# A change to a kernel

A Trainium2 kernel in raw Bass. Each change is traced through the code before it is run; then its result is given, and at the end why.

## The inputs

From the reference program:

~~~python
kernel_name = 'mk_adaln_attn_ffn_d1_seqx_r8_23c13e'
~~~

The reference program's inputs, by name, type and shape:

~~~text
x: float32 [32, 32, 256]
cond_2048: float32 [32, 256]
L0_cond_ada_w: float32 [256, 1536]
L0_cond_ada_b: float32 [1536]
L0_cond_qkv_w: float32 [256, 6144]
L0_cond_qkv_b: float32 [6144]
L0_cond_out_w: float32 [2048, 256]
L0_cond_out_b: float32 [256]
L0_cond_ffn_w1: float32 [256, 1024]
L0_cond_ffn_b1: float32 [1024]
L0_cond_ffn_w2: float32 [1024, 256]
L0_cond_ffn_b2: float32 [256]
L0_attn_Wz: float32 [256, 256]
L0_attn_bz: float32 [256]
L0_attn_Wn: float32 [256, 256]
L0_attn_bn: float32 [256]
L0_cond2_coupling: float32 [256, 256]
L0_cond2_bias: float32 [256]
L0_ffn_Wr: float32 [16, 256]
L0_ffn_br: float32 [16]
L0_ffn_W1: float32 [1024, 256]
L0_ffn_W2: float32 [256, 1024]
~~~

## The kernel

This version passes the check below. Parts that the changes do not touch are left out, as marked.

~~~python
from contextlib import ExitStack
import concourse.bass as bass
from concourse import mybir
ALU = mybir.AluOpType
ACT = mybir.ActivationFunctionType
F32 = mybir.dt.float32
F16 = mybir.dt.float16
BF16 = mybir.dt.bfloat16
AX_X = mybir.AxisListType.X
P = 128
B, T, D = 32, 32, 256
N = B * T
KB = D // P
H, DH = 16, 128
QUAD = 4
NQUAD = H // QUAD
HALF = N // 2
NH = N // HALF
G = N // P
NB4 = P // T
MLP = 4 * D
MB = MLP // P
# ... lines 23 to 25 left out
DT, EPSILON, ALPHA, BETA, CLAMP = 0.01, 0.08, 0.7, 0.8, 20.0
UNROLL = 4
STAGE_H = (0.5 * DT, 0.5 * DT, DT, DT / 6.0)
BIG = 3.0e38
PSHIFT = ALPHA / BETA
def recovery_rows():
    rows = [[1.0, 0.0, 0.0, 0.0, 0.0]]
    def slope(s):
        row = [-EPSILON * BETA * c for c in rows[s]]
        row[s + 1] += EPSILON
        return row
    for s in range(3):
        rows.append([a + STAGE_H[s] * b for a, b in zip(rows[0], slope(s))])
    rows.append([(-a + b + 2.0 * c + d) / 3.0 + STAGE_H[3] * e for a, b, c, d, e in zip(*rows, slope(3))])
# ... lines 40 to 42 left out
for _name, _n in (("ada_b", 12), ("q_b", H), ("k_b", H), ("v_b", H), ("out_b", KB), ("ffn_b1", MB), ("ffn_b2", KB),
# ... lines 44 to 54 left out
CSCALE = 64.0
SPLIT_ORDER = [("qk", 0), ("v", 0), ("v", 1), ("qk", 1), ("qk", 2), ("o", 0), ("o", 1), ("qk", 3)]
WSCALE = 16.0
def build(nc, xT, condT, ada_w, vecs, br, wqk, wv, wo, ffn_w1, ffn_w2, wzT, wnT, coupT, wrT, w1T, w2T, out):
    with ExitStack() as ctx:
        def sb(name, shape, dt=F32):
            return ctx.enter_context(nc.sbuf_tensor(name, shape, dt))
        def sem(name):
            return ctx.enter_context(nc.semaphore(name))
        bank = [ctx.enter_context(nc.psum_tensor(f"bank{i}", [P, 512], F32)) for i in range(NBANK)]
        score = ctx.enter_context(nc.psum_tensor("score", [P, 2, 512], F32))
        spare = ctx.enter_context(nc.psum_tensor("spare", [P, 512], F32))
        x_sb = sb("x_sb", [P, KB, N])
        cond_sb = sb("cond_sb", [P, KB, B])
        adaw_sb = sb("adaw_sb", [P, KB, 6 * D])
# ... lines 70 to 75 left out
        f2_sb = sb("f2_sb", [P, MB, D])
# ... lines 77 to 83 left out
        w2_sb = sb("w2_sb", [P, MB, D])
        ones = sb("ones", [P, P])
        ident = sb("ident", [P, P], BF16)
        ada = sb("ada", [P, 6, KB, B])
        centred = sb("centred", [P, KB, HALF])
        square = sb("square", [P, KB, HALF])
# ... lines 90 to 94 left out
        x1 = sb("x1", [P, KB, N])
# ... lines 96 to 98 left out
        hid = big[:, :].rearrange("p (m n) -> p m n", m=MB)
        hid_of = big[:, :].rearrange("p (s m n) -> p s m n", s=G, m=MB)
        ao_sb = sb("ao_sb", [P, QUAD, N])
        ao_pair = ao_sb[:].rearrange("p j n -> p (j n)").bitcast(F16).rearrange("p (j c n) -> p j c n", j=QUAD, c=2)
        x1_pair = x1[:].rearrange("p k n -> p (k n)").bitcast(F16).rearrange("p (c k n) -> p c k n", c=2, k=KB)
        pairs_sb = adaw_sb[:].rearrange("p k n -> p (k n)").bitcast(F16)
# ... lines 105 to 117 left out
        acc = sb("acc", [P, KB, N])
# ... lines 119 to 124 left out
        nneg = square[:, 0]
# ... lines 126 to 128 left out
        zb = square[:, 1]
        f1_pair = wqk_sb[:].rearrange("p j k w d -> p (j k w d)").bitcast(F16).rearrange("p (c n) -> p c n", c=2)
        f2_parts = (wv_sb[:].rearrange("p k n -> p (k n)").bitcast(F16), wo_sb[:].rearrange("p j n -> p (j n)").bitcast(F16))
        w1_pair = f2_sb[:].rearrange("p m n -> p (m n)").bitcast(F16).rearrange("p (c n) -> p c n", c=2)
        w2_pair = f1_sb[:].rearrange("p k n -> p (k n)").bitcast(F16).rearrange("p (c n) -> p c n", c=2)
        masked_pair = big[:, :].bitcast(F16).rearrange("p (s m c n) -> p s m c n", s=G, m=MB, c=2)
        hid_pair = big[:, :].bitcast(F16).rearrange("p (m c n) -> p m c n", m=MB, c=2)
        gelu_of = (npos[:], za[:])
        centred_of = ((centred[:, 0], centred[:, 1]), (nn_[:], tn[:]))
        square_of = ((square[:, 0], square[:, 1]), (npos[:], za[:]))
        drive = sb("drive", [P, KB, N])
# ... lines 140 to 152 stand in the diff
        sq = sb("sq", [P, KB * B])
        cub = sb("cub", [P, KB * B])
# ... lines 155 to 161 stand in the diff
        top8 = sb("top8", [P, G, 8])
        lgr = sb("lgr", [P, G, NBLK + TOPK])
        mask = sb("mask", [P, G, NBLK], BF16)
        maskx = ao_sb[:].rearrange("p j n -> p (j n)").bitcast(BF16).rearrange("p (g n) -> p g n", g=G)
        osb = x1
        def v_(name, j=None):
            a, b = VEC[name]
            return vec[:, a:b] if j is None else vec[:, a + j:a + j + 1]
        x_loaded = [sem(f"x_loaded{h}") for h in range(NH)]
        small_loaded = sem("small_loaded")
# ... lines 172 to 184 left out
        dve_step = sem("dve_step")
        pool_step = sem("pool_step")
        act_step = sem("act_step")
# ... lines 188 to 212 left out
        x3_ready = sem("x3_ready")
        gate_in = sem("gate_in")
        z_used = sem("z_used")
        drive_high = sem("drive_high")
        drive_low = sem("drive_low")
        eye_ready = sem("eye_ready")
        tn_ready = sem("tn_ready")
        q_ready = sem("q_ready")
        clip_ready = sem("clip_ready")
# ... lines 222 to 228 stand in the diff
        coupled = sem("coupled")
        p_ready = sem("p_ready")
        logits_ready = sem("logits_ready")
        chosen = sem("chosen")
        mask_ready = sem("mask_ready")
        act_mask_ready = sem("act_mask_ready")
        maskb_ready = sem("maskb_ready")
        hidden_ready = sem("hidden_ready")
        masked = sem("masked")
        masked_high_ready = sem("masked_high_ready")
        gelu_ready = sem("gelu_ready")
        h_ready = sem("h_ready")
        out_ready = sem("out_ready")
        stored = sem("stored")
        AFTER = NQUAD * USES_PER_PASS
        USE_F1 = [AFTER, AFTER + MB + KB]
        USE_GRU = [AFTER + 2 * MB + KB, AFTER + 2 * (MB + KB) + 2 * KB]
# ... lines 246 to 255 stand in the diff
            return start * (USES_PER_PASS // NBANK) + use // NBANK + 1
        NPAR = USES_PER_PASS // NBANK
        NSPLIT = len(SPLIT_ORDER)
        def split_arrays(kind, part):
            if kind == "qk":
                return wqk_sb[:, part].rearrange("p k w d -> p (k w d)"), wqk_pair[:, part % 2]
            if kind == "v":
                return wv_sb[:, part], wv_pair[:, :, part]
            o = slice(part * QUAD // 2, (part + 1) * QUAD // 2)
# ... lines 265 to 273 left out
        class Own:
            def __init__(self, eng, semaphore):
                self.eng, self.sem, self.n, self.base = eng, semaphore, 0, 0
            def step(self, ins):
                ins.then_inc(self.sem, 1)
                self.n += 1
            def wait(self):
                self.eng.wait_ge(self.sem, self.base + self.n)
# ... lines 282 to 288 left out
        def var_bank(n):
            return spare[:] if n % NH == 0 else score[:, 0]
# ... lines 291 to 294 left out
        def mask_bank(n):
            return (spare[:], score[:, 0], score[:, 1])[n % 3]
        s8 = score[:].rearrange("p a (g s) -> p (a g) s", g=4)
        block = ctx.enter_context(nc.Block())
        @block.sync
        def _(sp):
# ... lines 301 to 307 left out
            for dst, src in ((br_sb, br), (f1_sb, ffn_w1), (f2_sb, ffn_w2), (wz_sb, wzT), (wn_sb, wnT),
                             (coup_sb, coupT), (wr_sb, wrT), (w1_sb, w1T), (w2_sb, w2T)):
                sp.dma_start(dst[:], src).then_inc(late_loaded, 16)
            with sp.Fori(0, NQUAD - 1) as i:
                for t, (kind, part) in enumerate(SPLIT_ORDER):
# ... lines 313 to 315 left out
                    if kind == "qk":
                        sp.dma_start(wqk_sb[:, part],
                                     wqk[bass.ds(i * QUAD + QUAD + part, 1)].rearrange("a p k w d -> (a p) k w d")
                                     ).then_inc(qk_loaded[part], 16)
                    elif kind == "v":
                        sp.dma_start(wv_sb[:], wv[bass.ds(i + 1, 1)].rearrange("a p k n -> (a p) k n")
                                     ).then_inc(v_loaded, 16)
                    else:
                        sp.dma_start(wo_sb[:], wo[:, bass.ds(i * QUAD + QUAD, QUAD)]).then_inc(o_loaded, 16)
# ... lines 325 to 333 left out
        def _(pool):
# ... lines 335 to 338 left out
            nc.gpsimd.affine_select(out=ident[:], in_=ident[:], compare_op=ALU.not_equal, fill=1.0, base=0,
# ... lines 340 to 344 left out
            nc.gpsimd.affine_select(out=scaled_eye[:], in_=scaled_eye[:], compare_op=ALU.not_equal, fill=CSCALE, base=0,
                                    pattern=[[-1, P]], channel_multiplier=1).then_inc(eye_ready, 1)
            nc.gpsimd.drain().then_inc(ptx_cleared, 1)
            with pool.Fori(0, NQUAD) as i:
                def scale(t):
# ... lines 350 to 353 left out
                    nc.gpsimd.tensor_tensor(w, w, wscale[:], ALU.mult).then_inc(scaled_ready, 1)
                def split(t):
                    w, pair = split_arrays(*SPLIT_ORDER[t])
                    pool.wait_ge(w_high_ready, i * NSPLIT + t + 1)
                    nc.gpsimd.tensor_tensor(pair[:, 1], w, pair[:, 0], ALU.subtract).then_inc(split_ready, 1)
                def place_low(j):
                    for q in range(NB4):
                        s = slice(q * T, (q + 1) * T)
                        pool.wait_ge(high_placed, i * (QUAD * NB4) + NB4 * j + q + 1)
                        nc.gpsimd.tensor_tensor(ptx[s, 1, :, s], pt[s], ptx[s, 0, :, s], ALU.subtract
# ... lines 364 to 378 left out
            for parts in (range(0, 8), range(8, 16)):
                for t in parts:
                    w, _, _ = mlp_arrays(t)
                    nc.gpsimd.tensor_tensor(w, w, wscale[:], ALU.mult).then_inc(mlp_scaled, 1)
                for t in parts:
                    w, high_part, low_part = mlp_arrays(t)
                    pool.wait_ge(mlp_high_ready, t + 1)
                    nc.gpsimd.tensor_tensor(low_part, w, high_part, ALU.subtract).then_inc(mlp_split, 1)
            pool.wait_ge(mlp_split, 16)
        @block.scalar
        def _(act):
            own = Own(act, act_step)
            act.dma_start(cond_sb[:], condT).then_inc(small_loaded, 16)
            act.dma_start(adaw_sb[:], ada_w).then_inc(small_loaded, 16)
# ... lines 393 to 406 left out
            def x1_high(n):
                h = n % NH
                for k in range(KB):
                    s = slice(h * HALF, (h + 1) * HALF)
                    act.wait_ge(normed, n * KB + k + 1)
                    nc.scalar.activation(x1_pair[:, 0, k, s], drive[:, k, s], ACT.Copy).then_inc(x1_high_ready, 1)
# ... lines 413 to 423 left out
            with act.Fori(0, NQUAD) as i:
                def high(use, dst, bias=None):
                    act.wait_ge(full[bank_of(use)], i * NPAR + count_of(use))
                    src = bank[bank_of(use)][:]
                    if bias is None:
                        ins = nc.scalar.activation(dst, src, ACT.Copy)
                    else:
                        ins = nc.scalar.activation(dst, src, ACT.Identity, bias=bias)
                    ins.then_inc(high_ready, 1)
# ... lines 433 to 441 left out
                def weights_high(t):
                    w, pair = split_arrays(*SPLIT_ORDER[t])
                    act.wait_ge(scaled_ready, i * NSPLIT + t + 1)
                    nc.scalar.activation(pair[:, 0], w, ACT.Copy).then_inc(w_high_ready, 1)
# ... lines 446 to 448 left out
                def copy_scores(j):
                    act.wait_ge(scores_ready, i * QUAD + j + 1)
                    for q in range(NB4):
                        s = slice(q * T, (q + 1) * T)
                        nc.scalar.activation(sraw[s], s8[s, :, s], ACT.Copy).then_inc(scores_copied, 1)
                def place_high(j):
                    act.wait_ge(pt_ready, i * QUAD + j + 1)
                    for q in range(NB4):
                        s = slice(q * T, (q + 1) * T)
                        nc.scalar.activation(ptx[s, 0, :, s], pt[s], ACT.Copy).then_inc(high_placed, 1)
# ... lines 459 to 504 left out
            def mlp_high(t):
                w, high_part, _ = mlp_arrays(t)
                act.wait_ge(mlp_scaled, t + 1)
                nc.scalar.activation(high_part, w, ACT.Copy).then_inc(mlp_high_ready, 1)
# ... lines 509 to 520 left out
            for h in range(NH):
                for m in range(MB):
                    n = h * MB + m
# ... lines 524 to 530 left out
                    nc.scalar.activation(hid_pair[:, m, 0, h * HALF:(h + 1) * HALF], gelu_of[n % 2], ACT.Copy
# ... lines 532 to 535 left out
            def drive_bias(n):
                h, ob = n // KB, n % KB
                nb = B // NH
                act.wait_ge(z_used, n + 1)
                nc.scalar.activation(drive_pair[:, 0, :, ob * B + h * nb:ob * B + (h + 1) * nb],
# ... lines 541 to 547 left out
                        act.wait_ge(z_used, n - 1)
                    empty(use, tz_of[n % 2], ACT.Tanh, bias=hb[:, ob:ob + 1], scale=0.5)
                    empty(use + 1, nn_of[n % 2], ACT.Identity, bias=v_("bn", ob))
                    if n:
                        drive_bias(n - 1)
                    act.wait_ge(gate_in, n + 1)
                    nc.scalar.activation(tn[:], nneg, ACT.Tanh, scale=0.5).then_inc(tn_ready, 1)
                    n += 1
            drive_bias(n - 1)
            ROWS = recovery_rows()
# ... lines 558 to 592 stand in the diff
                    if n in GELU_AT:
                        half = GELU_AT.index(n)
# ... lines 595 to 603 stand in the diff
                                     ACT.Gelu, scale=1.0 / WSCALE).then_inc(gelu_ready, 1)
            act.wait_ge(chosen, 1)
            for g in ACT_EXPANDS:
                nc.scalar.activation(*mask_of(g), ACT.Copy).then_inc(act_mask_ready, 1)
            last_gelu(0)
            for h, (places, groups) in enumerate(LAST):
                for m in range(MB):
                    n = h * MB + m
                    act.wait_ge(masked, n + 1)
                    nc.scalar.activation(masked_pair[:, places, m, 0], gelu_of[n % 2].rearrange("p (g n) -> p g n", n=P),
                                         ACT.Copy).then_inc(masked_high_ready, 1)
                    if n == 2:
                        last_gelu(1)
                    if n in ACT_EXPANDS_LATE:
                        nc.scalar.activation(*mask_of(ACT_EXPANDS_LATE[n]), ACT.Copy).then_inc(act_mask_ready, 1)
        @block.tensor
        def _(pe):
# ... lines 621 to 624 left out
            def sum3(dst, operands, start=True, stop=True):
                for n, (a, b) in enumerate(operands):
                    mm(dst, a[:, 0], b[:, 0], start and n == 0, False)
                    mm(dst, a[:, 0], b[:, 1], False, False)
                    last = mm(dst, a[:, 1], b[:, 0], False, stop and n == len(operands) - 1)
                return last
            def mean_of(src, n):
                h = n % NH
                for k in range(KB):
                    last = mm(score[:, h], ones[:], src[:, k, h * HALF:(h + 1) * HALF], k == 0, k == KB - 1)
                last.then_inc(mean_ready, 1)
            def var_of(n):
                for k in range(KB):
                    pe.wait_ge(square_ready, n * KB + k + 1)
                    last = mm(var_bank(n), ones[:], square_of[n % NH][k], k == 0, k == KB - 1)
                last.then_inc(var_ready, 1)
# ... lines 641 to 647 left out
            for c in range(6 * KB):
                for k in range(KB):
                    last = mm(bank[0][:, c * B:(c + 1) * B], adaw_sb[:, k, c * P:(c + 1) * P], cond_sb[:, k],
                              k == 0, k == KB - 1)
            last.then_inc(ada_summed, 1)
            pe.wait_ge(x1_ready, NH)
            with pe.Fori(0, NQUAD) as i:
# ... lines 655 to 668 left out
                def scores(j):
# ... lines 670 to 673 left out
                    for g in range(G):
                        q, k = (qk_sb[:, j % 2, w, :, g * P:(g + 1) * P] for w in range(2))
                        last = parts3(score[:, g // 4, (g % 4) * P:(g % 4 + 1) * P], q, k)
                    last.then_inc(scores_ready, 1)
# ... lines 678 to 685 left out
                def mix(j):
# ... lines 687 to 690 left out
                    for h in range(NH):
                        use = USE_PV[j] + h
                        dst = fill(use)
                        for g in range(4 * h, 4 * h + 4):
                            last = parts3(dst[:, (g % 4) * P:(g % 4 + 1) * P], v_sb[:, g, :, j * DH:(j + 1) * DH],
                                          ptx[:, :, g])
                        last.then_inc(full[bank_of(use)], 1)
                def out_project(pair, c, js):
# ... lines 699 to 708 left out
                    last = sum3(dst[:], [(wo_pair[:, :, j, ob * P:(ob + 1) * P], ao_pair[:, j, :, h * HALF:(h + 1) * HALF])
                                         for j in js], first, end)
                    if end:
                        last.then_inc(full[bank_of(use)], 1)
# ... lines 713 to 740 left out
            def product(use, weights, rhs, nk):
                dst = fill(use)
                for k in range(nk):
                    last = mm(dst[:], weights(k), rhs(k), k == 0, k == nk - 1)
                last.then_inc(full[bank_of(use)], 1)
# ... lines 746 to 751 left out
            def hidden_layer(h):
# ... lines 753 to 756 left out
                for m in range(MB):
# ... lines 758 to 760 left out
            def output_layer(h):
# ... lines 762 to 764 left out
                for m in range(MB):
                    pe.wait_ge(hid_low_ready, h * MB + m + 1)
                    for ob in range(KB):
# ... lines 768 to 771 left out
                        last = mm(dst[ob][:], f2_parts[1][:, s], hi, False, m == MB - 1)
                        if m == MB - 1:
                            last.then_inc(full[bank_of(USE_F2[h] + ob)], 1)
# ... lines 775 to 786 left out
            def hidden(part):
                m, k, c = part // 6, part % 6 // 3, part % 3
                w = w1_pair[:, c // 2, k * MLP + m * P:k * MLP + (m + 1) * P]
                return mm(bank[m // 4][:, m % 4 * P:(m % 4 + 1) * P], w, (q_low if c == 1 else q_high)[:, k],
                          part % 6 == 0, part % 6 == 5)
            def logits(q, k):
                return mm(spare[:, 0:NBLK], q[:, k], wr_sb[:, k], k == 0, k == KB - 1)
# ... lines 794 to 796 left out
            with pe.Fori(0, T // UNROLL) as i:
                for n in range(4 * UNROLL):
                    dst = score[:, n % 2]
                    for c in range(2):
                        mm(dst[:, 0:KB * B], scaled_eye[:],
                           drive_pair[:, c, bass.ds(i * UNROLL + n // 4, 1)].rearrange("p a n -> p (a n)"), c == 0, False,
                           skip_group_check=True)
                    pe.wait_ge(th16_ready, i * (4 * UNROLL) + n + 1)
                    for parts, src, ready in ((coup_parts, th16, None), (coup_parts[0:1], thlo, lo_ready)):
                        if ready is not None:
                            pe.wait_ge(ready, i * (4 * UNROLL) + n + 1)
                        for part in parts:
                            for ob in range(KB):
                                for k in range(KB):
                                    last = mm(dst[:, ob * B:(ob + 1) * B], part[:, k, ob * P:(ob + 1) * P],
# ... lines 812 to 832 stand in the diff
                places, groups = LAST[h]
                if n == 0:
                    pe.wait_ge(mask_ready, len(DVE_EXPANDS))
                if m == 0:
                    pe.wait_ge(act_mask_ready, len(ACT_EXPANDS) + h * len(ACT_EXPANDS_LATE))
                if n >= 3:
                    pe.wait_ge(masked, n - 2)
                for g in range(len(groups)):
                    last = mm(mask_bank(n)[:, g * P:(g + 1) * P], maskx[:, places.start + g, m * P:(m + 1) * P],
                              ident[:], True, True)
                last.then_inc(maskb_ready, 1)
# ... lines 844 to 846 left out
            for h, (places, groups) in enumerate(LAST):
                dst = [fill(USE_G2[h] + ob) for ob in range(KB)]
                for k in range(MB):
                    pe.wait_ge(h_ready, h * MB + k + 1)
                    for ob in range(KB):
# ... lines 852 to 855 left out
                        last = mm(dst[ob][:], w2_pair[:, 1, s], hi, False, k == MB - 1)
                        if k == MB - 1:
                            last.then_inc(full[bank_of(USE_G2[h] + ob)], 1)
                    n = h * MB + k + 3
                    if n < NH * MB:
                        masks(n // MB, n % MB)
        @block.vector
        def _(dve):
            own = Own(dve, dve_step)
            V = nc.vector
            for b in range(NBANK):
                V.memset(sq[:, b:b + 1], 0.0).then_inc(free[b], 1)
# ... lines 868 to 874 left out
            def centre(src, n):
                h = n % NH
                dve.wait_ge(mean_ready, n + 1)
                for k in range(KB):
                    V.tensor_tensor(centred_of[h][k], src[:, k, h * HALF:(h + 1) * HALF], score[:, h], ALU.subtract
                                    ).then_inc(centred_ready, 1)
            def normalised(n, dst):
# ... lines 882 to 884 left out
                own.step(V.tensor_tensor(newton, rstd[:, h], rstd[:, h], ALU.mult))
                own.wait()
                own.step(V.scalar_tensor_tensor(newton, newton, -0.5, var[:, h], ALU.mult, ALU.mult))
                own.wait()
                own.step(V.scalar_tensor_tensor(rstd[:, h], newton, 1.5, rstd[:, h], ALU.add, ALU.mult))
                own.wait()
                for k in range(KB):
                    own.step(V.tensor_tensor(dst[:, k, s], centred_of[h][k], rstd[:, h], ALU.mult))
            def modulate(n, shift, scale, dst, apart=False):
# ... lines 894 to 896 left out
                for k in range(KB):
                    own.step(V.tensor_tensor(tok(dst[:, k, s]), tok(dst[:, k, s]), mod(scale, k, h), ALU.mult))
                own.wait()
                for k in range(KB):
                    last = V.tensor_tensor(tok(dst[:, k, s]), tok(dst[:, k, s]), mod(shift, k, h), ALU.add)
                    if apart:
                        last.then_inc(normed, 1)
                    elif k < KB - 1:
                        own.step(last)
                if apart:
                    for k in range(KB):
                        dve.wait_ge(x1_high_ready, n * KB + k + 1)
                        last = V.tensor_tensor(x1_pair[:, 1, k, s], dst[:, k, s], x1_pair[:, 0, k, s], ALU.subtract)
                        if k < KB - 1:
                            own.step(last)
                last.then_inc(x1_ready, 1)
# ... lines 913 to 916 left out
            for k in range(KB):
                own.step(V.tensor_copy(acc[:, k], v_("out_b", k).broadcast_to([P, N])))
# ... lines 919 to 921 left out
            own.step(V.tensor_tensor(
                ada[:].rearrange("p a k b -> p (a k) b"), bank[0][:, 0:12 * B].rearrange("p (a b) -> p a b", b=B),
                v_("ada_b").unsqueeze(2).broadcast_to([P, 12, B]), ALU.add))
            own.wait()
            for c in (SCALE1, SCALE2):
                own.step(V.tensor_scalar(ada[:, c], ada[:, c], 1.0, None, ALU.add))
# ... lines 928 to 933 left out
            with dve.Fori(0, NQUAD) as i:
                own.n, own.base = 0, i * STEPS + start
                for w, name in enumerate(("q_b", "k_b", "v_b")):
                    V.tensor_scalar(pass_b[:, w], vec[:, bass.ds(i * QUAD + VEC[name][0], QUAD)], WSCALE, None,
                                    ALU.mult).then_inc(bias_ready, 1)
                dve.wait_ge(bias_ready, i * 3 + 3)
                pairs = [0]
                def low(use, hi, lo, bias=None):
                    pairs[0] += 1
                    dve.wait_ge(high_ready, i * PAIRS + pairs[0])
                    if bias is None:
                        ins = V.tensor_tensor(lo, bank[bank_of(use)][:], hi, ALU.subtract)
                    else:
                        ins = V.scalar_tensor_tensor(lo, bank[bank_of(use)][:], bias, hi, ALU.add, ALU.subtract)
                    ins.then_inc(free[bank_of(use)], 1)
                def low_proj(j, k):
                    h, w = k // 2, k % 2
                    hi, lo = (qk_sb[:, j % 2, w, c, h * HALF:(h + 1) * HALF] for c in range(2))
                    low(USE_PROJ[j] + k, hi, lo, pass_b[:, w, j:j + 1])
                def shift(j):
# ... lines 954 to 956 left out
                    V.tensor_tensor(sc[:], sraw[:], smax[:].unsqueeze(2).broadcast_to([P, G, T]), ALU.subtract
                                    ).then_inc(shifted, 1)
                def normalise(j):
                    dve.wait_ge(exp_ready, i * QUAD + j + 1)
                    own.step(V.tensor_reduce(ssum[:], pe_[:], AX_X, ALU.add))
# ... lines 962 to 964 left out
                    own.step(V.tensor_tensor(pn[:], pe_[:], srec[:].unsqueeze(2).broadcast_to([P, G, T]), ALU.mult))
# ... lines 966 to 973 left out
                def low_values(*gs):
                    for g in gs:
                        low(USE_V[g], v_sb[:, g, 0], v_sb[:, g, 1])
                def low_pv(j):
                    for h in range(NH):
                        hi, lo = (ao_pair[:, j, c, h * HALF:(h + 1) * HALF] for c in range(2))
                        low(USE_PV[j] + h, hi, lo, pass_b[:, 2, j:j + 1])
                def add_heads(pair, c):
# ... lines 982 to 984 left out
                    V.scalar_tensor_tensor(a, bank[bank_of(use)][:], WSCALE ** -2, a, ALU.mult, ALU.add
# ... lines 986 to 1012 left out
                assert own.n == STEPS and pairs[0] == PAIRS
            own.n, own.base = start + NQUAD * STEPS, 0
            for use in range(AFTER - NBANK, AFTER):
                dve.wait_ge(free[bank_of(use)], count_of(use) + 1)
            for h in range(NH):
                s = slice(h * HALF, (h + 1) * HALF)
                for ob in range(KB):
                    own.step(V.tensor_tensor(tok(acc[:, ob, s]), tok(acc[:, ob, s]), mod(GATE1, ob, h), ALU.mult))
                own.wait()
                for ob in range(KB):
                    V.tensor_tensor(acc[:, ob, s], acc[:, ob, s], x_sb[:, ob, s], ALU.add).then_inc(x2_ready, 1)
# ... lines 1024 to 1029 left out
            def hidden_lows(h):
                for m in range(MB):
                    n = h * MB + m
                    hi, lo = (hid_pair[:, m, c, h * HALF:(h + 1) * HALF] for c in range(2))
                    dve.wait_ge(hid_high_ready, n + 1)
                    V.tensor_tensor(lo, gelu_of[n % 2], hi, ALU.subtract).then_inc(hid_low_ready, 1)
            def wait_full(use):
                dve.wait_ge(full[bank_of(use)], count_of(use))
            def residual(h):
                s = slice(h * HALF, (h + 1) * HALF)
                for ob in range(KB):
                    use = USE_F2[h] + ob
                    wait_full(use)
                    tmp = centred[:, ob]
                    V.scalar_tensor_tensor(tok(tmp), tok(bank[bank_of(use)][:]), 1.0 / WSCALE, mod(GATE2, ob, h),
                                           ALU.mult, ALU.mult).then_inc(free[bank_of(use)], 1)
                    dve.wait_ge(free[bank_of(use)], count_of(use) + 1)
                    V.tensor_tensor(acc[:, ob, s], acc[:, ob, s], tmp, ALU.add).then_inc(x3_ready, 1)
            def min_gru(h):
                s = slice(h * HALF, (h + 1) * HALF)
                for ob in range(KB):
                    n = h * KB + ob
                    use = USE_GRU[h] + 2 * ob
                    def coefficients():
                        dve.wait_ge(free[bank_of(use)], count_of(use) + 1)
                        own.step(V.tensor_scalar(za[:], tz_of[n % 2], -0.5, 0.5, ALU.mult, ALU.add))
                        own.step(V.tensor_scalar(zb, tz_of[n % 2], 0.5, 0.5, ALU.mult, ALU.add))
# ... lines 1057 to 1062 left out
                    own.step(V.tensor_scalar(npos[:], nn_of[n % 2], 0.0, 0.5, ALU.max, ALU.add))
                    dve.wait_ge(tn_ready, n + 1)
                    own.wait()
                    own.step(V.scalar_tensor_tensor(npos[:], tn[:], 0.5, npos[:], ALU.mult, ALU.add))
                    own.wait()
                    own.step(V.tensor_tensor(zb, zb, npos[:], ALU.mult))
                    own.wait()
                    a0, b0 = tok(za[:])[:, :, 0:1], tok(zb)[:, :, 0:1]
                    own.step(V.scalar_tensor_tensor(b0, a0, 0.5, b0, ALU.mult, ALU.add))
# ... lines 1072 to 1074 left out
                    own.step(V.tensor_tensor_scan(npos[:], za[:], zb, 0.0, ALU.mult, ALU.add))
                    own.wait()
                    V.tensor_tensor(drive[:, ob, s], x_sb[:, ob, s], npos[:], ALU.add).then_inc(z_used, 1)
                    dve.wait_ge(z_used, n + 1)
                    if n:
                        drive_lows(n - 1)
            def drive_lows(n):
                h, ob = n // KB, n % KB
                at = slice(ob * B + h * (B // NH), ob * B + (h + 1) * (B // NH))
                dve.wait_ge(drive_high, n + 1)
                V.scalar_tensor_tensor(drive_pair[:, 1, :, at],
# ... lines 1086 to 1092 stand in the diff
            hidden_lows(0)
            dve.wait_ge(late_loaded, 9 * 16)
            own.step(V.tensor_scalar(coup_rest[:], coup_sb[:], CSCALE, None, ALU.mult))
            own.wait()
            own.step(V.tensor_copy(coup_parts[0][:], coup_rest[:]))
            own.wait()
            own.step(V.tensor_tensor(coup_parts[1][:], coup_rest[:], coup_parts[0][:], ALU.subtract))
            own.wait()
            V.tensor_scalar(hb[:], v_("bz"), 0.5, None, ALU.mult).then_inc(coup_ready, 1)
            bias2 = sq[:].rearrange("p (k b) -> p k b", k=KB)
            own.step(V.tensor_tensor(bias2, ada[:, GATE2], v_("ffn_b2").unsqueeze(2).broadcast_to([P, KB, B]), ALU.mult))
            own.wait()
            for k in range(KB):
                own.step(V.tensor_tensor(tok(acc[:, k]), tok(acc[:, k]),
                                         bias2[:, k].unsqueeze(2).broadcast_to([P, B, T]), ALU.add))
            own.wait()
            residual(0)
            hidden_lows(1)
            dve.wait_ge(hid_low_ready, NH * MB)
# ... lines 1112 to 1205 stand in the diff
            own.step(V.tensor_tensor(lg[:, :, 0:NBLK], lg[:, :, 0:NBLK],
                                     br_sb[:].unsqueeze(1).broadcast_to([P, G, NBLK]), ALU.add))
            own.wait()
            for g in range(G):
                own.step(V.max(top8[:, g], lg[:, g]))
            own.wait()
            for g in range(G):
                own.step(V.match_replace(lgr[:, g], top8[:, g], lg[:, g], -BIG))
            own.wait()
            V.tensor_scalar(mask[:], lgr[:, :, 0:NBLK], -BIG, None, ALU.is_equal).then_inc(chosen, 1)
# ... lines 1216 to 1218 left out
            for h, (places, groups) in enumerate(LAST):
                if G - 1 in groups:
                    dve.wait_ge(gelu_ready, 2)
                def low_part(m):
                    n = h * MB + m
                    dve.wait_ge(masked_high_ready, n + 1)
                    V.tensor_tensor(masked_pair[:, places, m, 1], gelu_of[n % 2].rearrange("p (g n) -> p g n", n=P),
                                    masked_pair[:, places, m, 0], ALU.subtract).then_inc(h_ready, 1)
                for m in range(MB):
                    n = h * MB + m
# ... lines 1229 to 1231 left out
                    V.tensor_tensor(gelu_of[n % 2].rearrange("p (g n) -> p g n", n=P), hid_of[:, places, m],
                                    mask_bank(n).rearrange("p (g n) -> p g n", n=P), ALU.mult).then_inc(masked, 1)
                    if m:
                        low_part(m - 1)
                low_part(MB - 1)
            for h, (places, groups) in enumerate(LAST):
                for ob in range(KB):
# ... lines 1239 to 1241 left out
                    for a, b in runs(groups):
                        V.scalar_tensor_tensor(osb[:, ob, a * P:b * P].rearrange("p (t b) -> p t b", b=B),
                                        bank[bank_of(use)][:, at * P:(at + b - a) * P].rearrange(
                                            "p (t b) -> p t b", b=B), 1.0 / WSCALE,
                                        drive[:, ob].rearrange("p (b t) -> p t b", t=T)[:, a * UNROLL:b * UNROLL],
                                        ALU.mult, ALU.add).then_inc(out_ready, 1)
                        at += b - a
def kernel(**inputs):
# ... lines 1250 to 1258 left out
    arrays = {
        "xT": rows(a["x"].transpose(2, 0, 1).reshape(D, N)),
# ... lines 1261 to 1281 left out
    out = nc.dram_tensor("out_0_dram", (P, KB, N), F32, kind="ExternalOutput").ap()
    build(nc, *args, out)
    r = run_bass_kernel_spmd(nc, [arrays], core_ids=[0])
    got = r.results[0]["out_0_dram"].reshape(P, KB, T, B)
    return np.ascontiguousarray(got.transpose(3, 2, 1, 0).reshape(B, T, D))
~~~

## The check

Each version is built for the chip and then run in the instruction-level simulator with its race detector on. The run must end, and the outputs must be finite and agree with the reference within bounds. A version can fail by a data race, a semaphore race, a deadlock, NaN or inf, wrong values, a read of memory that it has not written, or a refusal by the build. The simulator fills memory that was never written with NaN and refuses most reads of bytes that still belong to an earlier tile. The race detector takes semaphore waits and drains, with what follows from them, as order. Queue order serves between TensorE's matmuls and transposes, except in the row-tile case below; on another engine it does not order a compute instruction's write after an earlier compute instruction's read, whatever the distance. It also counts as data races, when nothing orders them, two engines on one PSUM bank and 32-partition quadrant, reads included; two matmuls from different row tiles of one tiling mode into one bank and quadrant; and two Pool instructions in which different Q7 cores both read or both write the same 16 partitions, the cores being counted from each operand's start partition. A wait on an engine's compute instruction covers its earlier compute instructions. Most reads of SBUF or PSUM bytes last written under another tensor's name are refused, padding included.

## Change 1, to the kernel above

~~~diff
--- before.py
+++ after.py
@@ -140,13 +140,11 @@
         drive_pair = sb("drive_pair", [P, 2, T, KB * B], F16)
         c2_shifted = sb("c2_shifted", [P, KB])
         scaled_eye = sb("scaled_eye", [P, P], F16)
-        qs = sb("qs", [P, 4, KB * B])
+        qs = sb("qs", [P, 3, KB, B])
         ps = sb("ps", [P, KB * B])
         pscaled = sb("pscaled", [P, 5, KB * B])
-        padded = adaw_sb[:].rearrange("p k n -> p (k n)")[:, 0:KB * (T + UNROLL) * B].rearrange(
-            "p (k t b) -> p k t b", k=KB, t=T + UNROLL)
-        trace = padded[:, :, UNROLL - 1:]
-        q_group = centred[:, 0, 0:KB * P].rearrange("p (k n) -> p k n", k=KB)
+        q_group = sb("q_group", [P, KB, UNROLL, B])
+        q_flat = q_group[:].rearrange("p k t b -> p k (t b)")
         th16 = sb("th16", [P, KB * B], F16)
         th32 = sb("th32", [P, KB * B])
         thlo = sb("thlo", [P, KB * B], F16)
@@ -155,7 +153,7 @@
         base = sb("base", [P, KB * B])
         lin = sb("lin", [P, 3, KB * B])
         pacc = sb("pacc", [P, KB * B])
-        qn = sb("qn", [P, KB * B])
+        qn = sb("qn", [P, KB, B])
         q_high = sb("q_high", [P, KB, P], F16)
         q_low = sb("q_low", [P, KB, P], F16)
         lg = sb("lg", [P, G, NBLK + TOPK])
@@ -222,7 +220,8 @@
         p_scaled = sem("p_scaled")
         q_high_ready = sem("q_high_ready")
         q_low_ready = sem("q_low_ready")
-        trace_done = sem("trace_done")
+        q_clipped = sem("q_clipped")
+        logits_done = sem("logits_done")
         th16_ready = sem("th16_ready")
         th32_ready = sem("th32_ready")
         lo_ready = sem("lo_ready")
@@ -246,10 +245,9 @@
         USE_F2 = [AFTER + MB, AFTER + 2 * MB + KB + 2 * KB]
         USE_G2 = [AFTER + 2 * (MB + KB) + 2 * KB * NH + KB * h for h in range(NH)]
         LAST = [(slice(G // 2, G), list(range(G // 2 - 1, G - 1))), (slice(0, G // 2), [G - 1, *range(G // 2 - 1)])]
-        HIDDEN_AT = {n: range(5 * (n - 4), 5 * (n - 3)) for n in range(4, 10)} | {
-            n: range(30 + 6 * (n - 10), 36 + 6 * (n - 10)) for n in range(10, 13)}
-        GELU_AT = (10, 14)
-        LOGITS_FROM, LOGITS_AT = 3, 6
+        HIDDEN_AT = {n: range(5 * (n - 4), min(5 * (n - 3), 6 * MB)) for n in range(4, 14)}
+        GELU_AT = (9, 14)
+        LOGITS_FROM, LOGITS_AT = 1, 6
         def bank_of(use):
             return use % NBANK
         def count_of(use, start=0):
@@ -558,35 +556,22 @@
             PSCALE = [-h * row[0] for h, row in zip(STAGE_H, ROWS)] + [ROWS[4][0]]
             def scale_p(j):
                 nc.scalar.activation(pscaled[:, j], ps[:], ACT.Copy, scale=PSCALE[j]).then_inc(p_scaled, 1)
-            start = own.n
-            act.wait_ge(p_ready, 1)
-            scale_p(0)
-            scale_p(1)
             with act.Fori(0, T // UNROLL) as i:
                 for u, s in ((u, s) for u in range(UNROLL) for s in range(4)):
                     n = 4 * u + s
                     act.wait_ge(q_ready, i * (4 * UNROLL) + n + 1)
-                    src = qs[:, s] if s else qn[:]
+                    src = (qs[:, s - 1] if s else qn[:]).rearrange("p k b -> p (k b)")
                     nc.scalar.activation(th16[:], src, ACT.Tanh).then_inc(th16_ready, 1)
                     nc.scalar.activation(th32[:], src, ACT.Tanh).then_inc(th32_ready, 1)
                     if s == 0:
-                        for j in range(2, 5):
+                        act.wait_ge(p_ready, i * UNROLL + u + 1)
+                        for j in range(4):
                             scale_p(j)
                     if s == 1:
-                        nc.scalar.activation(
-                            padded[:, :, bass.ds(i * UNROLL + u + UNROLL - 1, 1), :].rearrange("p k a b -> p (k a) b"),
-                            qs[:, 0].rearrange("p (k b) -> p k b", k=KB), ACT.Copy).then_inc(trace_done, 1)
-                    if n == 2:
-                        act.wait_ge(trace_done, i * UNROLL + 1)
-                        own.step(nc.scalar.activation(q_group.rearrange("p k (t b) -> p k t b", b=B),
-                                                      padded[:, :, bass.ds(i * UNROLL, UNROLL), :], ACT.Copy))
-                    if n == 3:
-                        act.wait_ge(act_step, start + i + 1)
-                        nc.scalar.activation(q_high[:], q_group, ACT.Copy).then_inc(q_high_ready, 1)
-                    if s == 3:
-                        act.wait_ge(p_ready, i * UNROLL + u + 2)
-                        scale_p(0)
-                        scale_p(1)
+                        scale_p(4)
+                    if n == 1:
+                        act.wait_ge(q_clipped, i * UNROLL + 1)
+                        nc.scalar.activation(q_high[:], q_flat, ACT.Copy).then_inc(q_high_ready, 1)
                     if n == LOGITS_AT:
                         nc.scalar.activation(lg[:, bass.ds(i, 1), 0:NBLK].rearrange("p a c -> p (a c)"),
                                              spare[:, 0:NBLK], ACT.Copy)
@@ -595,9 +580,8 @@
                         nc.scalar.activation(
                             hid_of[:, bass.ds(i, 1), half * 4:(half + 1) * 4].rearrange("p a m n -> p (a m n)"),
                             bank[half][:], ACT.Gelu, scale=1.0 / WSCALE)
-            act.wait_ge(trace_done, T + 1)
-            nc.scalar.activation(q_high[:].rearrange("p k (t b) -> p k t b", b=B), trace[:, :, T - UNROLL + 1:],
-                                 ACT.Copy).then_inc(q_high_ready, 1)
+            act.wait_ge(q_clipped, T + 1)
+            nc.scalar.activation(q_high[:], q_flat, ACT.Copy).then_inc(q_high_ready, 1)
             def last_gelu(half):
                 act.wait_ge(hidden_ready, half + 1)
                 nc.scalar.activation(hid_of[:, 0, half * 4:(half + 1) * 4].rearrange("p m n -> p (m n)"), bank[half][:],
@@ -812,21 +796,24 @@
                                               src[:, k * B:(k + 1) * B], False, False, skip_group_check=True)
                     last.then_inc(coupled, 1)
                     if n in (LOGITS_FROM, LOGITS_FROM + 1):
-                        logits(q_group, n - LOGITS_FROM)
+                        if n == LOGITS_FROM:
+                            pe.wait_ge(q_clipped, i * UNROLL + 1)
+                        last = logits(q_flat, n - LOGITS_FROM)
+                        if n > LOGITS_FROM:
+                            last.then_inc(logits_done, 1)
                     if n in HIDDEN_AT:
                         if n == min(HIDDEN_AT):
-                            pe.wait_ge(q_low_ready, i + 1)
+                            pe.wait_ge(q_low_ready, i * KB + KB)
                         for part in HIDDEN_AT[n]:
                             hidden(part)
-            flat = trace.rearrange("p k t b -> p k (t b)")[:, :, B:]
-            pe.wait_ge(trace_done, T + 1)
-            logits(flat[:, :, N - P:], 0)
-            logits(flat[:, :, N - P:], 1).then_inc(logits_ready, 1)
+            pe.wait_ge(q_clipped, T + 1)
+            logits(q_flat, 0)
+            logits(q_flat, 1).then_inc(logits_ready, 1)
             def last_hidden(half):
                 for part in range(24 * half, 24 * half + 24):
                     last = hidden(part)
                 last.then_inc(hidden_ready, 1)
-            pe.wait_ge(q_low_ready, T // UNROLL + 1)
+            pe.wait_ge(q_low_ready, KB * (T // UNROLL + 1))
             last_hidden(0)
             def masks(h, m):
                 n = h * MB + m
@@ -1086,7 +1073,7 @@
                                        drive[:, ob, h * HALF:(h + 1) * HALF].rearrange("p (b t) -> p t b", t=T),
                                        c2_shifted[:, ob:ob + 1], drive_pair[:, 0, :, at], ALU.add, ALU.subtract
                                        ).then_inc(drive_low, 1)
-            own.step(V.memset(padded[:, :, 0:UNROLL - 1], 0.0))
+            own.step(V.memset(q_group[:], 0.0))
             V.tensor_scalar(ps[:], cond_sb[:].rearrange("p k b -> p (k b)"), PSHIFT, None, ALU.subtract).then_inc(p_ready, 1)
             own.step(V.tensor_scalar(c2_shifted[:], v_("c2_b"), PSHIFT, None, ALU.subtract))
             own.wait()
@@ -1112,94 +1099,99 @@
             min_gru(0)
             residual(1)
             min_gru(1)
-            V.tensor_copy(qn[:], cond_sb[:].rearrange("p k b -> p (k b)")).then_inc(q_ready, 1)
+            V.tensor_copy(qn[:], cond_sb[:]).then_inc(q_ready, 1)
             drive_lows(KB * NH - 1)
-            dve.wait_ge(q_ready, 1)
             H1, H2, H6 = STAGE_H[0], STAGE_H[2], STAGE_H[3]
             ROWS = recovery_rows()
-            RK = 23
-            start = own.n
             stt = V.scalar_tensor_tensor
-            q_ = lambda s: qs[:, s]
-            with dve.Fori(0, T // UNROLL) as i:
-                own.n, own.base = 0, i * (UNROLL * RK) + start
-                def mark(ins):
-                    own.step(ins)
-                    return own.n
-                def wait_for(n):
-                    dve.wait_ge(dve_step, own.base + n)
-                for u in range(UNROLL):
-                    t4, t5 = i * (4 * UNROLL) + 4 * u, i * (5 * UNROLL) + 5 * u
-                    def square(s):
-                        return mark(V.tensor_tensor(sq[:], q_(s), q_(s), ALU.mult))
-                    def cube(s, squared, own_q):
-                        wait_for(squared)
-                        return mark(stt(cub[:], sq[:], -3.0 - 3.0 * own_q / STAGE_H[s], q_(s), ALU.add, ALU.mult))
-                    def low(s):
-                        dve.wait_ge(th32_ready, t4 + s + 1)
-                        V.tensor_tensor(thlo[:], th32[:], th16[:], ALU.subtract).then_inc(lo_ready, 1)
-                    def based(s, cubed, linear):
-                        wait_for(cubed)
-                        return mark(stt(base[:], cub[:], -STAGE_H[s] / 3.0, linear, ALU.mult, ALU.add))
-                    def stage(s, n):
-                        wait_for(n)
-                        dve.wait_ge(coupled, t4 + s + 1)
-                        stt(q_(s + 1) if s < 3 else qn[:], score[:, s % 2, 0:KB * B], STAGE_H[s] / CSCALE, base[:],
-                            ALU.mult, ALU.add).then_inc(q_ready, 1)
-                        dve.wait_ge(q_ready, t4 + s + 2)
-                    clipped = mark(V.tensor_scalar(q_(0), qn[:], CLAMP, -CLAMP, ALU.min, ALU.max))
-                    wait_for(clipped)
-                    squared = square(0)
-                    dve.wait_ge(p_scaled, t5 + 2)
-                    lined2 = mark(stt(lin[:, 0], q_(0), 1.0 - H1 * ROWS[1][1], pscaled[:, 1], ALU.mult, ALU.add))
-                    cubed = cube(0, squared, 1.0)
-                    low(0)
-                    dve.wait_ge(p_scaled, t5 + 3)
-                    lined3 = mark(stt(lin[:, 1], q_(0), 1.0 - H2 * ROWS[2][1], pscaled[:, 2], ALU.mult, ALU.add))
-                    stage(0, based(0, cubed, pscaled[:, 0]))
-                    dve.wait_ge(p_scaled, t5 + 4)
-                    lined4 = mark(stt(lin[:, 2], q_(0), -1.0 / 3.0 - H6 * ROWS[3][1], pscaled[:, 3], ALU.mult, ALU.add))
-                    squared = square(1)
-                    wait_for(lined3)
-                    lined3 = mark(stt(lin[:, 1], q_(1), -H2 * ROWS[2][2], lin[:, 1], ALU.mult, ALU.add))
-                    cubed = cube(1, squared, 0.0)
-                    low(1)
-                    wait_for(lined4)
-                    lined4 = mark(stt(lin[:, 2], q_(1), 1.0 / 3.0 - H6 * ROWS[3][2], lin[:, 2], ALU.mult, ALU.add))
-                    wait_for(lined2)
-                    stage(1, based(1, cubed, lin[:, 0]))
-                    dve.wait_ge(p_scaled, t5 + 5)
-                    summed = mark(stt(pacc[:], q_(0), ROWS[4][1], pscaled[:, 4], ALU.mult, ALU.add))
-                    squared = square(2)
-                    wait_for(lined4)
-                    lined4 = mark(stt(lin[:, 2], q_(2), 2.0 / 3.0 - H6 * ROWS[3][3], lin[:, 2], ALU.mult, ALU.add))
-                    cubed = cube(2, squared, 0.0)
-                    low(2)
-                    wait_for(summed)
-                    summed = mark(stt(pacc[:], q_(1), ROWS[4][2], pacc[:], ALU.mult, ALU.add))
-                    wait_for(lined3)
-                    stage(2, based(2, cubed, lin[:, 1]))
-                    wait_for(summed)
-                    summed = mark(stt(pacc[:], q_(2), ROWS[4][3], pacc[:], ALU.mult, ALU.add))
-                    squared = square(3)
-                    wait_for(summed)
-                    summed = mark(stt(pacc[:], q_(3), ROWS[4][4], pacc[:], ALU.mult, ALU.add))
-                    cubed = cube(3, squared, 1.0 / 3.0)
-                    low(3)
-                    wait_for(summed)
+            def kb(ap):
+                return ap.rearrange("p (k b) -> p k b", k=KB)
+            def mark(ins):
+                own.step(ins)
+                return own.n
+            def low(t, s):
+                dve.wait_ge(th32_ready, 4 * t + s + 1)
+                V.tensor_tensor(thlo[:], th32[:], th16[:], ALU.subtract).then_inc(lo_ready, 1)
+            def stage(t, s, own_q, q, linear, ready, second=None, third=None, late=False):
+                squared = mark(V.tensor_tensor(kb(sq[:]), q, q, ALU.mult))
+                if second:
+                    second()
+                if late:
+                    low(t, s)
+                dve.wait_ge(dve_step, squared)
+                cubed = mark(stt(kb(cub[:]), kb(sq[:]), -3.0 - 3.0 * own_q / STAGE_H[s], q, ALU.add, ALU.mult))
+                if not late:
+                    low(t, s)
+                ready()
+                dve.wait_ge(dve_step, cubed)
+                based = mark(stt(base[:], cub[:], -STAGE_H[s] / 3.0, linear, ALU.mult, ALU.add))
+                if third:
+                    third()
+                if t % UNROLL == 0 and s >= 2:
+                    split_q(t // UNROLL, s - 2)
+                dve.wait_ge(dve_step, based)
+                dve.wait_ge(coupled, 4 * t + s + 1)
+                stt(qs[:, s] if s < 3 else qn[:], kb(score[:, s % 2, 0:KB * B]), STAGE_H[s] / CSCALE, kb(base[:]),
+                    ALU.mult, ALU.add).then_inc(q_ready, 1)
+            def clip_q(t):
+                dve.wait_ge(q_ready, 4 * t + 1)
+                if t % UNROLL == 1:
+                    dve.wait_ge(logits_done, t // UNROLL + 1)
+                    dve.wait_ge(q_low_ready, KB * (t // UNROLL + 1))
+                V.tensor_scalar(q_group[:, :, (t - 1) % UNROLL], qn[:], CLAMP, -CLAMP, ALU.min, ALU.max
+                                ).then_inc(q_clipped, 1)
+            def split_q(n, k):
+                dve.wait_ge(q_high_ready, n + 1)
+                V.tensor_tensor(q_low[:, k], q_flat[:, k], q_high[:, k], ALU.subtract).then_inc(q_low_ready, 1)
+            summed = None
+            for t in range(T):
+                q0 = q_group[:, :, (t - 1) % UNROLL]
+                q1, q2, q3 = (qs[:, s] for s in range(3))
+                scaled = lambda j: dve.wait_ge(p_scaled, 5 * t + j + 1)
+                lined, added = [None] * 3, [None]
+                def line(n, q, row, j=None):
+                    src = kb(pscaled[:, j] if j is not None else lin[:, n])
+                    if j is not None:
+                        scaled(j)
+                    else:
+                        dve.wait_ge(dve_step, lined[n])
+                    lined[n] = mark(stt(kb(lin[:, n]), q, row, src, ALU.mult, ALU.add))
+                def add_p(q, row):
+                    if added[0] is None:
+                        scaled(4)
+                        src = pscaled[:, 4]
+                    else:
+                        dve.wait_ge(dve_step, added[0])
+                        src = pacc[:]
+                    added[0] = mark(stt(kb(pacc[:]), q, row, kb(src), ALU.mult, ALU.add))
+                if t:
+                    dve.wait_ge(dve_step, summed)
+                    summed = mark(stt(kb(pacc[:]), q3, ROWS[4][4], kb(pacc[:]), ALU.mult, ALU.add))
+                clip_q(t)
+                if t:
+                    dve.wait_ge(dve_step, summed)
                     V.tensor_scalar(ps[:], pacc[:], CLAMP - PSHIFT, -CLAMP - PSHIFT, ALU.min, ALU.max).then_inc(p_ready, 1)
-                    wait_for(lined4)
-                    stage(3, based(3, cubed, lin[:, 2]))
-                    if u == 0:
-                        dve.wait_ge(q_high_ready, i + 1)
-                        V.tensor_tensor(q_low[:], q_group, q_high[:], ALU.subtract).then_inc(q_low_ready, 1)
-                assert own.n == RK * UNROLL, own.n
-            own.n, own.base = start + T * RK, 0
-            V.tensor_scalar(trace[:, :, T], qn[:].rearrange("p (k b) -> p k b", k=KB), CLAMP, -CLAMP, ALU.min,
-                            ALU.max).then_inc(trace_done, 1)
-            dve.wait_ge(q_high_ready, T // UNROLL + 1)
-            V.tensor_tensor(q_low[:].rearrange("p k (t b) -> p k t b", b=B), trace[:, :, T - UNROLL + 1:],
-                            q_high[:].rearrange("p k (t b) -> p k t b", b=B), ALU.subtract).then_inc(q_low_ready, 1)
+                dve.wait_ge(q_clipped, t + 1)
+                stage(t, 0, 1.0, q0, pscaled[:, 0], lambda: scaled(0), late=True)
+                line(0, q0, 1.0 - H1 * ROWS[1][1], 1)
+                dve.wait_ge(q_ready, 4 * t + 2)
+                stage(t, 1, 0.0, q1, lin[:, 0], lambda: dve.wait_ge(dve_step, lined[0]),
+                      second=lambda: line(1, q0, 1.0 - H2 * ROWS[2][1], 2),
+                      third=lambda: line(2, q0, -1.0 / 3.0 - H6 * ROWS[3][1], 3))
+                line(1, q1, -H2 * ROWS[2][2])
+                dve.wait_ge(q_ready, 4 * t + 3)
+                stage(t, 2, 0.0, q2, lin[:, 1], lambda: dve.wait_ge(dve_step, lined[1]),
+                      second=lambda: line(2, q1, 1.0 / 3.0 - H6 * ROWS[3][2]),
+                      third=lambda: line(2, q2, 2.0 / 3.0 - H6 * ROWS[3][3]))
+                add_p(q0, ROWS[4][1])
+                dve.wait_ge(q_ready, 4 * t + 4)
+                stage(t, 3, 1.0 / 3.0, q3, lin[:, 2], lambda: dve.wait_ge(dve_step, lined[2]),
+                      second=lambda: add_p(q1, ROWS[4][2]),
+                      third=lambda: add_p(q2, ROWS[4][3]))
+                summed = added[0]
+            clip_q(T)
+            for k in range(KB):
+                split_q(T // UNROLL, k)
             dve.wait_ge(logits_ready, 1)
             own.step(V.tensor_copy(lg[:, 0, 0:NBLK], spare[:, 0:NBLK]))
             own.wait()
~~~

### Trace

1. Hunks in order.
- Buffers: `qs` becomes [P,3,KB,B]. `padded` and `trace` go. `q_group` becomes its own tensor [P,KB,4,B] with the view `q_flat`. `qn` is reshaped.
- Semaphores: `trace_done` is replaced by `q_clipped` and `logits_done`.
- Schedule: `HIDDEN_AT` is five parts per index over 4..13, `GELU_AT` goes from (10, 14) to (9, 14), and `LOGITS_FROM` from 3 to 1.
- ACT loop: `scale_p` moves to s==0 and s==1, the trace copies go, and `q_high` is made at n==1.
- PE loop: logits read `q_flat`, a wait on `q_clipped` is added, `logits_done` is incremented, and the `q_low_ready` thresholds scale by KB.
- Vector: the memset goes to `q_group`, and the recurrence is unrolled over T=32 with `stage`, `clip_q`, `split_q`, `line` and `add_p`.

2. Space and shapes. `q_group` adds 2*4*32*4 = 1024 bytes per partition and `qs` gives back 256. The total cannot be formed from the printed lines. `q_group[:, :, j]`, `qs[:, s]` and `kb(...)` are all [P,2,32]. `qs[:, s - 1]` holds stages 1..3, and `q_flat` is [P,2,128], matching `q_high`.

3. Contents of `q_group`. `clip_q(0)` writes slot (-1)%4 = 3, over the memset zeros whose step is followed by `own.wait()`. t=1..4 write slots 0..3. ACT waits for `q_clipped` at i*4+1: 1, 5, ..., 29, and finally 33. Value 5 means times 1..4 are present, and 33 means 29..32. The groups equal the old windows.

4. Can a slot be overwritten while group 0 is read? `clip_q(1)` waits for `logits_done` 1 (PE index 2, the second logits matmul) and for `q_low_ready` 2, both splits of t=0. The splits waited for `q_high_ready`, so ACT's read is covered too. At t=5 the thresholds are 2 and 4; at t=29 they are 8 and 16. t=32 writes slot 3 with no extra wait, but the t=29 waits already cover group 7. Closed.

5. Deadlock around these waits? `split_q(0, 0)` sits in stage (0,2) and needs `q_high_ready` 1, which ACT produces at n=1 after `q_clipped` 1. `logits_done` 1 follows coupled index 2 on PE, whose needs are already met. PE index 4 needs `q_low_ready` 2, given in stage (0,3). ACT needs `p_ready` t+1, which Vector gives before the recurrence for t=0 and right after `clip_q(t)` for later t; `p_scaled` reaches 5t+5 at s==1. The tail has `q_low_ready` 18 = KB*9. There is no cycle.

6. Vector hazards. `sq`, `cub` and `base` are each rewritten only after a `dve_step` or `q_ready` wait covering the reader. `lin` chains through `lined[n]`. `pacc` is read by the `p_ready` instruction; before `add_p` rewrites it, waits on later marks (`squared`, `cubed`) cover that instruction. `ps` is rewritten after `p_scaled` reached 5(t-1)+5 in `add_p`. The counts stay absolute, since `own.base` is 0.

7. `q_low` and `q_high` against hidden matmuls. The last hidden part of trip 0 is at index 13. Stage (3,2) waits for coupled index 14, which follows it on PE. `split_q(1, 0)` at t=4 and ACT's `q_high` after `q_clipped` 5 are therefore ordered.

8. Hidden parts against the Gelu reads. `hidden(part)` writes `bank[m // 4]` with m = part // 6, so bank 0 takes parts 0..23 and bank 1 parts 24..47. The new table gives index 4: 0..4, 5: 5..9, 6: 10..14, 7: 15..19, 8: 20..24, 12: 40..44, 13: 45..47. Is each half complete before its Gelu?

9. ACT's only wait near the Gelu at n is `act.wait_ge(q_ready, i * (4 * UNROLL) + n + 1)`. `q_ready` starts at 1 and the stage of index m raises it to m+2, so ACT at n=9, i=0 needs value 10, from stage index 8. That stage waited for `coupled` 4*2+0+1 = 9, the increment at PE index 8. On PE, `last.then_inc(coupled, 1)` comes before `for part in HIDDEN_AT[n]: hidden(part)`. A wait on that matmul covers only earlier PE work, so hidden parts through index 7 are covered: parts 0..19. Parts 20..23, issued at index 8 into bank 0, are not.

10. Does another wait supply the order? At n=9, u=2 and s=1: `scale_p(4)` has no wait, `p_ready` belongs to s==0, and `q_clipped` to n==1. `GELU_AT` is followed directly by `half = ...` and the activation reading `bank[half][:]`. Vector's `logits_done` waits concern PE index 2, and `hidden_ready` comes only after the loop. Nothing orders matmuls 20..23 before the ACT read of bank 0.

11. The same arithmetic on the old table: Gelu at 10 covers hidden through index 8, parts 0..24, enough for bank 0. Gelu at 14 covers through index 12, which ended at 47. The old schedule fit exactly, which confirms the count.

12. Second half, new: Gelu at 14 covers through index 12, parts 0..44. Parts 45..47 (m=7, bank 1) at index 13 are uncovered, so this is a second race of the same kind. The Trainium skill's PSUM page says that a TensorE write and a ScalarE read on one bank and quadrant must be kept apart by a semaphore, by bank rather than by address. Here even the addresses overlap.

13. Logits and `spare`: indices 1 and 2 write, and ACT reads at n=6 with coverage through index 4. The next write at i=1, index 1 follows `th16_ready` 18, later than that read. Closed.

14. Weighing. The new `q_group` protocol, its thresholds and the tail hold. The unordered pair is ACT's Gelu of bank 0 at n=9 against hidden parts 20..23, first met in trip 0; bank 1 at n=14 follows. Timing would probably let the matmuls finish first, so values might well be right, but no semaphore gives that order. The forecast is a data race on PSUM.

Verdict before the run: it fails with a data race (chance of passing: 4 in 100).

### Result

The version failed with a data race.

~~~text
PsumBankConflict: PSUM bank conflict (core 0): Activation READ(bank0) and the earlier PE WRITE(bank0) both use PSUM bank 0, partitions 0-31, and nothing orders them: the earlier instruction is PE instruction #1936 and engine Activation is only synchronized with PE instructions through #1932.
Prior Instruction I-1963 :  PE Matmult out=[dt.float32@bank0_set+384:[[512, 128], [1, 128]]] in=[dt.float16@q_high_set+128:[[256, 128], [1, 128]], dt.float16@f2_sb_set+3456:[[4096, 128], [1, 128]]] start_tensor_calc=False stop_tensor_calc=True tile_size=(128, 128) tile_position=(0, 0) 
Current Instruction I-814 : ACT Activation out=[dt.float32@big_set:R[Activation_tmp_812][[8192, 128], [1, 512]]] in=[dt.float32@bank0_set:[[512, 128], [1, 512]], 0, 0.0625, 0] func=ActivationFunctionType.Gelu 
~~~

## Trying a fix

Steps 8 to 10 found it: the Activation READ(bank0) is the Gelu at n=9, and PE instruction #1936 is a `hidden` matmul of index 8, beyond the covered #1932. Step 12's bank 1 slip is mended too: the Gelus need indices 10 and 15.

~~~diff
--- before.py
+++ after.py
@@ -247,5 +247,5 @@
         LAST = [(slice(G // 2, G), list(range(G // 2 - 1, G - 1))), (slice(0, G // 2), [G - 1, *range(G // 2 - 1)])]
         HIDDEN_AT = {n: range(5 * (n - 4), min(5 * (n - 3), 6 * MB)) for n in range(4, 14)}
-        GELU_AT = (9, 14)
+        GELU_AT = (10, 15)
         LOGITS_FROM, LOGITS_AT = 1, 6
         def bank_of(use):
~~~

A Gelu at n covers hidden parts through index n-2: 10 covers parts 0 to 24, and 15 covers all 48. The next trip rewrites bank 1 at index 8, behind `th16_ready`. After trip 7, `last_hidden` waits for `q_low_ready` 18, which follows ACT's ninth `q_high_ready` and so the Gelu at 15. No count or space changes. The remaining risk is a second fault that this race hid; the recounted q_group, q_low and p_scaled waits hold. Chance of passing: 91 in 100.

The patched version passed the check.

The run confirms that 10 and 15 order both reads behind the matmuls that fill their banks; the patched version was not run on a chip. The patch cures the fault with no added wait, but gives up the change's read index 9 and leaves the second Gelu at the trip's last index. Filling bank 0 by index 7 and bank 1 by index 12 in `HIDDEN_AT` would be another place. Neither half was tested alone.

## Why change 1 failed

The deciding rule is the Trainium skill's PSUM page: TensorE and ScalarE on one bank and quadrant must be kept apart by semaphore, because hardware does not arbitrate. Before the change, each bank's last hidden part stood two indices before its Gelu, which the `coupled` to `q_ready` chain covers.

Overlap on a chip would raise `PSUM_COLLISION` and can return wrong data, so the fault is real. Whether the timing would overlap there is not run.

The trace in hindsight. The forecast was right. Steps 8 and 9 decided it, and the message bears out their count. Step 10 correctly excluded other waits, and step 11 recounted the old table as a fit.

One slip: step 1 says "five parts per index over 4..13", but index 13 has three, 45..47, as step 8 states.

Step 12's second fault is real by the same count, though the message names only bank 0 and no run showed it alone. The patched version moves that read to 15 and no longer has it. Its pass fits the closures of steps 3 to 7 and 13 under the checker. Step 14's guess that values might be right is not run.

To carry over. When the matmuls that fill a PSUM bank, or the read of that bank, are moved to other pipeline indices, recount which of them precede the semaphore increment that the bank's reader depends on. Matmuls issued after the increment in the same index are not covered.
